# A change to a kernel

A Trainium2 kernel in raw Bass. Each change is traced through the code before it is run; then its result is given, and at the end why.

## The inputs

From the reference program:

~~~python
kernel_name = 'mk_early_fusion_d2_tok_img768_r4_1d703c'
~~~

The reference program's inputs, by name, type and shape:

~~~text
x: float32 [32, 3, 128, 128]
txt: float32 [32, 32, 192]
L0_tok_weight: float32 [192, 3, 16, 16]
L0_tok_move_bias: float32 [3]
L0_attn_Wq: float32 [192, 192]
L0_attn_bq: float32 [192]
L0_attn_Wk: float32 [192, 192]
L0_attn_bk: float32 [192]
L0_attn_Wv: float32 [192, 192]
L0_attn_bv: float32 [192]
L0_attn_Wo: float32 [192, 192]
L0_attn_bo: float32 [192]
L0_ffn_slots: float32 [64, 192]
L0_ffn_scale: float32 [64]
L0_ffn_fc1_weight: float32 [64, 192, 768]
L0_ffn_fc1_bias: float32 [64, 768]
L0_ffn_fc2_weight: float32 [64, 768, 192]
L0_ffn_fc2_bias: float32 [64, 192]
L0_ffn_norm_weight: float32 [192]
L1_attn_Wq: float32 [192, 192]
L1_attn_Wk: float32 [192, 192]
L1_attn_Wv: float32 [192, 192]
L1_ffn_Wr: float32 [192, 8]
L1_ffn_W1: float32 [8, 192, 768]
L1_ffn_b1: float32 [8, 768]
L1_ffn_W2: float32 [8, 768, 192]
L1_ffn_b2: float32 [8, 192]
~~~

## The kernel

This version passes the check below. Parts that the changes do not touch are left out, as marked.

~~~python
from contextlib import ExitStack
import itertools
import math
import numpy as np
import concourse.bass as bass
from concourse import mybir
F32 = mybir.dt.float32
BF16 = mybir.dt.bfloat16
F32R = mybir.dt.float32r
ALU = mybir.AluOpType
ACT = mybir.ActivationFunctionType
AX = mybir.AxisListType
B = 32
T_IMG, T_TXT = 64, 32
T = T_IMG + T_TXT
D = 192
HALF = D // 2
# ... lines 18 to 20 left out
NH, DH = 12, 16
HH = NH // 2
HPAD = 32
# ... lines 24 to 26 left out
def slot_rows():
    rows = np.arange(NS)
# ... lines 29 to 33 left out
NS = 64
# ... lines 35 to 42 left out
NU = 6
PER = 4
NE = 8
# ... lines 46 to 51 left out
NTOK = B * T
NX = 4
NPAIR = 2 * B
assert NTILES >= (2 * NTOK + NE * 127) // 128 and UNIT == SC * FC * D
EPS = 1e-5
UNROLL = 4
def item(eng, sem, b, per=1):
    eng.wait_ge(sem, b * per + per)
def reused(eng, sem, b, depth, per=1):
    if not isinstance(b, int) or b >= depth:
        eng.wait_ge(sem, b * per - (depth - 1) * per)
def steps(eng, n, stages, unroll=UNROLL, depth=UNROLL):
    last = max(lag for _, lag in stages)
    first = -(-(last + depth) // unroll) * unroll
    for t in range(first):
        for stage, lag in stages:
            if t >= lag:
                stage(t - lag, (t - lag) % unroll)
    end = n // unroll
    with eng.Fori(first // unroll, end) as j:
        for u in range(unroll):
            for stage, lag in stages:
                stage(j * unroll + (u - lag), (u - lag) % unroll)
    for t in range(end * unroll, n + last):
        for stage, lag in stages:
            if t - lag < n:
                stage(t - lag, (t - lag) % unroll)
def few_steps(n, stages, unroll=2):
    for t in range(n + max(lag for _, lag in stages)):
        for stage, lag in stages:
            if 0 <= t - lag < n:
                stage(t - lag, (t - lag) % unroll)
class Prog:
# ... lines 85 to 87 left out
    def phase_sem(self, name):
        s = self.nc.alloc_semaphore(name)
        self.live.append(s)
        return s
# ... lines 92 to 95 left out
def build(nc, A):
    with ExitStack() as ctx:
        g = Prog(nc)
        def sem(name):
            return ctx.enter_context(nc.semaphore(name))
        def sb(name, shape, dt=F32):
            return ctx.enter_context(nc.sbuf_tensor(name, shape, dt))
        g.ident = sb("ident", [128, 128])
# ... lines 104 to 107 left out
        g.stats = sb("stats", [T, B, 6])
        g.rstd = sb("rstd", [T, B])
        g.nmr = sb("nmr", [T, B])
        g.lnt = sb("lnt", [T, 4, B])
# ... lines 112 to 114 left out
        g.s_a1 = sem("s_a1")
# ... lines 116 to 125 left out
        psum = ctx.enter_context(nc.psum_tensor("psum", [128, 8, 512], F32))
        g.ps = psum
        with ExitStack() as lists:
            def small(name, shape):
                return lists.enter_context(nc.sbuf_tensor(name, shape, F32))
            with ExitStack() as layer0:
                def small0(name, shape):
                    return layer0.enter_context(nc.sbuf_tensor(name, shape, F32))
# ... lines 134 to 138 left out
                with ExitStack() as weights:
                    def weight(name, shape):
                        return weights.enter_context(nc.sbuf_tensor("a_" + name, shape, F32))
# ... lines 142 to 159 left out
def carve(whole, shapes):
    at = 0
    for rows, *rest in shapes:
        size = math.prod(rest)
        part = whole[0:rows, at:at + size]
# ... lines 165 to 167 left out
def layernorm_scale(eng_v, eng_s, g, s):
    st = g.stats
    mean, half_diff, var, sq = (g.lnt[:, i, :] for i in range(4))
    if eng_v is not None:
        v = eng_v
        v.tensor_tensor(mean, st[:, :, 1], st[:, :, 4], ALU.add).then_inc(s, 1)
        v.tensor_tensor(half_diff, st[:, :, 1], st[:, :, 4], ALU.subtract).then_inc(s, 1)
        v.tensor_tensor(var, st[:, :, 2], st[:, :, 5], ALU.add).then_inc(s, 1)
        v.wait_ge(s, 3)
        v.tensor_tensor(half_diff, half_diff, half_diff, ALU.mult).then_inc(s, 1)
        v.tensor_scalar(var, var, 1.0 / D, EPS, ALU.mult, ALU.add).then_inc(s, 1)
        v.wait_ge(s, 5)
        v.scalar_tensor_tensor(var, half_diff, 0.25, var, ALU.mult, ALU.add).then_inc(s, 1)
        v.wait_ge(s, 7)
        v.reciprocal(g.rstd[:, :], sq).then_inc(s, 1)
        v.wait_ge(s, 8)
        v.scalar_tensor_tensor(g.nmr[:, :], mean, -0.5, g.rstd[:, :], ALU.mult, ALU.mult).then_inc(s, 1)
        v.wait_ge(s, 9)
    if eng_s is not None:
        eng_s.wait_ge(s, 6)
        eng_s.activation(sq, var, ACT.Sqrt).then_inc(s, 1)
def expert_weights(nc, g, held):
    def halves(name, shape):
        return held.enter_context(nc.sbuf_tensor("w_" + name, shape, F32R))
# ... lines 192 to 214 left out
ORDER = use_order()
TURN = {unit: u for u, unit in enumerate(ORDER)}
def load_unit(sp, A, g, u):
    gr, part = ORDER[u]
# ... lines 219 to 240 left out
def attention0(nc, A, g):
    CH = 4
# ... lines 243 to 251 left out
    with ExitStack() as ctx:
        def sem(name):
            return g.phase_sem("a_" + name)
        def sb(name, shape, dt=F32):
            return ctx.enter_context(nc.sbuf_tensor("a_" + name, shape, dt))
        wqk, wv, wo, bo, hmask, sl, sl_scale = (
            g.a0[n] for n in ("wqk", "wv", "wo", "bo", "hmask", "sl", "sl_scale"))
        xn = sb("xn", [T, 2, D])
# ... lines 260 to 265 left out
        vv = last[0:T, n_p:n_p + n_vv].rearrange("p (i h d) -> p i h d", i=4, h=NH)
# ... lines 267 to 274 left out
        mx = sb("mx", [T, 2, NH])
# ... lines 276 to 278 left out
        spread = sb("spread", [T, 2, 2, CH])
# ... lines 280 to 282 left out
        cs = sb("cs", [T, 2, 3, CH])
# ... lines 284 to 286 left out
        x_raw, x_sign, w_raw, w_sign, ones, sf, move, keep = (
# ... lines 288 to 292 left out
        s_we, s_ones, s_wsign, s_wabs, s_sfps, s_sf = (
# ... lines 294 to 296 left out
        s_sign, s_row, s_edge, s_tile, s_out, s_est, s_lnv, s_lnl, s_lnr, s_nmr = (
# ... lines 298 to 300 left out
        s_xn, s_bo, s_xTp, s_xTs, s_qp, s_kp, s_vp, s_qs, s_ks, s_vs = (
            sem(n) for n in ("xn", "bo", "xTp", "xTs", "qp", "kp", "vp", "qs", "ks", "vs"))
        s_sc, s_mx, s_sub, s_exp, s_sum = (sem(n) for n in ("sc", "mx", "sub", "exp", "sum"))
        s_pTp, s_pTs, s_oTp, s_oTs, s_op, s_res, s_st, s_mv = (
            sem(n) for n in ("pTp", "pTs", "oTp", "oTs", "op", "res", "st", "mv"))
        s_sl, s_slT, s_mid, s_spread, s_ln = (sem(n) for n in ("sl", "slT", "mid", "spread", "ln"))
# ... lines 307 to 331 left out
        block = ctx.enter_context(nc.Block())
# ... lines 333 to 350 left out
        def _(sp):
            sp.dma_start(w_raw, A["tok_w"].rearrange("(k p) e -> p k e", p=128)).then_inc(s_we, 16)
            sp.dma_start(move, A["tok_move"]).then_inc(s_we, 16)
            sp.dma_start(keep, A["tok_keep"]).then_inc(s_we, 16)
            for c in range(NCH):
                sp.dma_start(x_raw[:, c, :, :],
                             A["x_patches"][:, :, c * CHT:(c + 1) * CHT].rearrange("k p n -> p k n")).then_inc(s_x[c], 16)
                sp.dma_start(g.h[T_IMG:T, of_part(c), :], A["txt"][of_part(c)].rearrange("b t d -> t b d")).then_inc(s_txt[c], 16)
                if c == 0:
                    sp.dma_start(g.ident[:, :], A["ident"]).then_inc(g.s_const, 16)
                    load_attention0(sp, A, g)
            sp.wait_ge(s_out, 2 * NCH * TPC)
            for n in range(NU - 1):
                load_unit(sp, A, g, n)
            sp.wait_ge(s_sc, B)
            sp.wait_ge(s_pTp, NG * B)
            sp.wait_ge(s_oTp, B)
            load_unit(sp, A, g, NU - 1)
        @block.gpsimd
        def _(pool):
# ... lines 371 to 386 left out
            def norm_input(b):
                pool.wait_ge(s_nmr, b // SPC + 1)
                if b >= 2:
                    pool.wait_ge(s_xTp, b - 1)
                pool.tensor_scalar(xn[:, b % 2, :], g.h[:, b, :], g.rstd[:, b:b + 1], g.nmr[:, b:b + 1],
                                   ALU.mult, ALU.add).then_inc(s_xn, 1)
# ... lines 393 to 430 left out
        def _(act):
# ... lines 432 to 436 left out
            def first_scale(c):
                part = g.lnt[:, 3, of_part(c)]
# ... lines 439 to 544 left out
        def _(v):
            def residual(b):
# ... lines 547 to 556 left out
            def subtract(b):
# ... lines 558 to 578 left out
            def spreads(q):
                rows = mv[:, chunk(q), :].rearrange("p b two -> p two b")[:, 1, :]
# ... lines 581 to 638 left out
            def first_spread(c):
                st = g.stats[:, of_part(c), :]
                mean, half_diff, var = (g.lnt[:, i, of_part(c)] for i in range(3))
# ... lines 642 to 647 left out
                v.tensor_scalar(var, var, 1.0 / D, EPS, ALU.mult, ALU.add).then_inc(s_lnv, 1)
                v.wait_ge(s_lnv, 6 * c + 5)
                v.scalar_tensor_tensor(var, half_diff, 0.25, var, ALU.mult, ALU.add).then_inc(s_lnv, 1)
            def first_shift(c):
                v.wait_ge(s_lnr, c + 1)
# ... lines 653 to 659 left out
            v.tensor_scalar(sl_n[:, 0:1], sl_n[:, 0:1], EPS * EPS, None, ALU.max).then_inc(s_sl, 1)
# ... lines 661 to 692 left out
        def _(pe):
# ... lines 694 to 701 left out
            pe.wait_ge(s_ones, 1)
# ... lines 703 to 718 left out
            def transposes(t):
                if t < B:
                    pe.wait_ge(s_xn, t + 1)
                if t >= LAG:
                    pe.wait_ge(s_u, t - LAG + 1)
                if t >= 2:
                    pe.wait_ge(s_vs, min(t - 1, B))
                if t >= 1:
                    pe.wait_ge(s_xTs, t)
# ... lines 728 to 734 left out
                mm.then_inc(s_xTp, 1)
            def project(bank, xk, m):
# ... lines 737 to 740 left out
            def project_q(b):
                pe.wait_ge(s_xTs, b + 1)
# ... lines 743 to 747 left out
            def project_kv(b):
# ... lines 749 to 752 left out
                pe.wait_ge(s_xTs, b + 2)
                pe.matmul(bank_v, xu[0:HALF, b % CH, 0, :], wv[0:HALF, 0, :], start=True, stop=False)
                pe.matmul(bank_v, xu[:, b % CH, 1, :], wv[:, 1, :], start=False, stop=True).then_inc(s_vp, 1)
            def score(b):
# ... lines 757 to 759 left out
                for hf in range(2):
                    for r in range(NG):
                        rows = slice(HPAD * r, HPAD * r + HPAD)
                        mm = pe.matmul(g.ps[0:T, 3 + r, 2 * hf * T:2 * (hf + 1) * T], qT[rows, b % 2, hf, :],
                                       kT[rows, b % 2, hf, :, :].rearrange("p a t -> p (a t)"), start=True, stop=True,
                                       tile_position=(HPAD * r, 0))
                mm.then_inc(s_sc, 1)
            def turn(r):
                def stage(b):
                    if r == 0:
                        pe.wait_ge(s_exp, b + 1)
# ... lines 771 to 778 left out
            def values(b):
                pe.wait_ge(s_vs, b + 1)
                pe.wait_ge(s_pTs, (b + 1) * NG)
                if b >= 1:
                    pe.wait_ge(s_res, b)
# ... lines 784 to 799 left out
            def products(q):
# ... lines 801 to 806 left out
                pe.wait_ge(s_xTs, q * CH + LAG + CH)
# ... lines 808 to 810 left out
            def last_product(b):
# ... lines 812 to 815 left out
                pe.wait_ge(s_xTs, b + LAG + 1)
# ... lines 817 to 862 left out
            for t in range(LAST + 1):
                of_batch(t, 4, values)
                of_batch(t, 2, score)
# ... lines 866 to 878 left out
                    last_product(B - 4)
                if t >= B + 2:
                    of_batch(t, LAG, last_product)
                of_chunk(t, 2 * CH + 3, turn_dispatch)
                of_batch(t, 3, turn(2))
                of_batch(t, 1, project_kv)
                if t < B + CH:
                    of_chunk(t, 2 * CH + 3, turn_combine)
                    of_chunk(t, 3 * CH + 2, gather)
                if t == B + CH:
                    gather(END - 1)
            gather(END)
            turn_combine(END)
def soft_moe(nc, A, g):
    with ExitStack() as ctx:
        def sb(name, shape, dt=F32):
            return ctx.enter_context(nc.sbuf_tensor("m_" + name, shape, dt))
# ... lines 896 to 902 stand in the diff
            return g.phase_sem("f_" + name)
        def sb(name, shape, dt=F32):
            return ctx.enter_context(nc.sbuf_tensor("f_" + name, shape, dt))
        NCK = 2 * FC
        N2 = F // 2
        hid = sb("hid", [128, 2, F])
        hT = sb("hT", [128, 2, NCK, 128])
        b1 = sb("b1", [128, NGR, NCK, SC])
        s_y2T = sem("y2T")
        s_b1, s_b2, s_h1, s_hid_a, s_hid_v, s_hTp, s_hb, s_gelu, s_y2p, s_y2s = (
            sem(n) for n in ("b1", "b2", "h1", "hid_a", "hid_v", "hTp", "hb", "gelu", "y2p", "y2s"))
        b_h = [[g.ps[:, 2 * n + r, 0:N2] for r in range(2)] for n in range(2)]
        b_hT = [g.ps[:, 4 + q, :] for q in range(3)]
        b_y = g.ps[:, 7, 0:2 * D].rearrange("p (m d) -> p m d", m=4)
        block = ctx.enter_context(nc.Block())
        @block.sync
        def _(sp):
            sp.dma_start(b1[:, :, :, :], A["slot_b1"].rearrange("p (g k c) -> p g k c", g=NGR, k=NCK)).then_inc(s_b1, 16)
            for quad in range(4):
                sp.dma_start(g.y2[32 * quad:32 * quad + 32, :, :], A["fc2_b"][quad].unsqueeze(0).broadcast_to(
                    [B, HALF, SH])).then_inc(s_b2, 16)
            for u in range(NU, NGR * PER):
                gr, part = ORDER[u - NU]
                if part < 2:
                    sp.wait_ge(s_h1, 2 * gr + 2)
                else:
                    sp.wait_ge(s_y2p, 2 * gr + part - 1)
                load_unit(sp, A, g, u)
            load_attention1(sp, A, g)
        @block.scalar
        def _(act):
            def evacuate(gr):
                for n in range(2):
                    act.wait_ge(s_h1, 2 * gr + n + 1)
                    if gr >= 1:
                        act.wait_ge(s_hTp, 3 * gr)
                    act.activation(hid[:, 0, n * N2:(n + 1) * N2], b_h[n][0], ACT.Copy).then_inc(s_hid_a, 1)
            def gelu(gr):
                for q in range(3):
                    act.wait_ge(s_hb, 3 * gr + q + 1)
                    piece = hT[:, gr % 2, 4 * q:4 * q + 4, :]
                    act.activation(piece, piece, ACT.Gelu).then_inc(s_gelu, 1)
            evacuate(0)
            for gr in range(NGR):
                gelu(gr)
                if gr + 1 < NGR:
                    evacuate(gr + 1)
        @block.vector
        def _(v):
            def evacuate(gr):
                for n in range(2):
                    v.wait_ge(s_h1, 2 * gr + n + 1)
                    if gr >= 1:
                        v.wait_ge(s_hTp, 3 * gr)
                    v.tensor_copy(hid[:, 1, n * N2:(n + 1) * N2], b_h[n][1]).then_inc(s_hid_v, 1)
            def add_bias(gr):
                for q in range(3):
                    v.wait_ge(s_hTp, 3 * gr + q + 1)
# ... lines 961 to 966 left out
            def y_copy(gr):
# ... lines 968 to 970 left out
                rows = g.y2[:, :, 4 * gr:4 * gr + 4].rearrange("p d s -> p s d")
                v.tensor_tensor(rows, b_y, rows, ALU.add).then_inc(s_y2s, 1)
# ... lines 973 to 980 left out
            v.transpose(g.y2T.rearrange("p d b -> p (d b)"), g.y2[:, :, :].rearrange("p d s -> p (d s)")).then_inc(s_y2T, 1)
        @block.tensor
        def _(pe):
# ... lines 984 to 987 left out
            def first(gr):
# ... lines 989 to 992 left out
                for n in range(2):
                    for k in range(KQ):
                        for c in range(SC):
                            for r in range(2):
                                rows = slice(64 * r, 64 * r + 64)
                                mm = pe.matmul(b_h[n][r][B * c:B * (c + 1), :], g.yT[rows, k, SC * gr + c, :],
                                               w1[c // 2][rows, c % 2, k, n * N2:(n + 1) * N2],
                                               start=(k == 0), stop=(k == KQ - 1), tile_position=(64 * r, B * c))
                    mm.then_inc(s_h1, 1)
            def turn(gr):
                pe.wait_ge(s_hid_a, 2 * gr + 2)
                pe.wait_ge(s_hid_v, 2 * gr + 2)
                for q in range(3):
                    if gr >= 1:
                        pe.wait_ge(s_hb, 3 * (gr - 1) + q + 1)
                    for m in range(4):
                        r, k = (4 * q + m) // FC, (4 * q + m) % FC
                        mm = pe.transpose(b_hT[q][:, 128 * m:128 * (m + 1)], hid[:, r, 128 * k:128 * (k + 1)], g.ident[:, :])
                    mm.then_inc(s_hTp, 1)
            def second(gr):
                for r in range(2):
                    w2 = landed(gr, 2 + r).rearrange("p (c k d) -> p c k d", c=SC, k=FC)
                    pe.wait_ge(s_gelu, 3 * gr + 2 + r)
                    if gr >= 1:
                        pe.wait_ge(s_y2s, gr)
                    for j in range(2):
                        for k in range(FC):
                            for quad in range(4):
                                c, half = 2 * j + quad % 2, quad // 2
                                mm = pe.matmul(b_y[32 * quad:32 * quad + 32, 2 * r + j, :],
                                               hT[:, gr % 2, FC * r + k, B * c:B * (c + 1)],
                                               w2[:, c, k, half * HALF:(half + 1) * HALF], start=(k == 0),
                                               stop=(k == FC - 1), tile_position=(0, 32 * quad))
                    mm.then_inc(s_y2p, 1)
            first(0)
            for gr in range(NGR):
                turn(gr)
# ... lines 1030 to 1067 stand in the diff
            return g.phase_sem("b_" + name)
# ... lines 1069 to 1075 stand in the diff
        rb = sb("rb", [T, 2, 2 * D])
        qkT = sb("qkT", [HALF, 2, 4, T])
        p = sb("p", [T, 2, T])
        pT = sb("pT", [T, 2, T])
        sc = sb("sc", [T, 4, 4])
# ... lines 1081 to 1091 stand in the diff
        b_v = g.ps[0:T, 2, 0:D]
        b_rT = g.ps[0:HALF, 3, 0:4 * T].rearrange("p (m t) -> p m t", m=4)
        b_sc = g.ps[0:T, 4, 0:T]
        b_pT = g.ps[0:T, 5, 0:T]
        b_o = g.ps[0:T, 6, 0:D]
        b_hT = g.ps[0:HALF, 7, 0:2 * T].rearrange("p (k t) -> p k t", k=2)
        b_g = g.ps[0:T, 7, 2 * T:2 * T + NE]
# ... lines 1099 to 1107 stand in the diff
            sp.dma_start(g.tokid[:, :], A["tokid"]).then_inc(g.s_rw, 16)
# ... lines 1109 to 1128 stand in the diff
                reused(v, s_pTp, b, 2)
                v.tensor_tensor(p[:, k, :], b_sc, mask[:, :], ALU.add).then_inc(s_msk, 1)
                item(v, s_msk, b)
                v.tensor_reduce(sc[:, i, 0:1], p[:, k, :], AX.X, ALU.max).then_inc(s_mx, 1)
                item(v, s_mx, b)
                v.tensor_scalar(sc[:, i, 1:2], sc[:, i, 0:1], -SCALE, None, ALU.mult).then_inc(s_nm, 1)
            def inverse(b, i):
                item(v, s_exp, b)
                v.reciprocal(sc[:, i, 3:4], sc[:, i, 2:3]).then_inc(s_rs, 1)
            def residual(b, i):
                item(v, s_rs, b)
                item(v, s_o, b)
                reused(v, s_hTp, b, 4)
                reused(v, s_keep, b, 4)
                v.scalar_tensor_tensor(hn[:, i, :].unsqueeze(1), b_o.unsqueeze(1), sc[:, i, 3:4], g.h[:, bass.ds(b, 1), :],
                                       ALU.mult, ALU.add).then_inc(s_res, 1)
            def statistics(b, i):
                item(v, s_res, b)
                v.bn_stats(g.stats[:, bass.ds(b, 1), :].rearrange("p a s -> p (a s)"), hn[:, i, :]).then_inc(s_st, 1)
# ... lines 1148 to 1162 stand in the diff
            def add_parts(b, i):
                k = i % 2
                item(pool, s_ra, b)
                pool.tensor_tensor(ra[:, k, :], ra[:, k, :], rb[:, k, :], ALU.add).then_inc(s_rot, 1)
            def split_low(b, i):
                n = b - SPLIT_AT
                if 0 <= n < len(g.pieces):
                    _, full, hi, lo = g.pieces[n]
                    pool.wait_ge(g.s_hi, n + 1)
                    pool.tensor_tensor(lo, full, hi.bitcast(F32), ALU.subtract).then_inc(g.s_lo, 1)
            few_steps(B, [(keep, 5), (add_parts, 2), (split_low, 1)], UNROLL)
        @block.scalar
        def _(act):
            def x_copy(b, i):
                item(act, s_xTp, b)
                reused(act, s_v, b, 2)
                act.activation(xT[:, i % 2, :, :], b_x, ACT.Copy).then_inc(s_xTs, 1)
            def r_copy(b, i):
                item(act, s_rTp, b)
                reused(act, s_sc, b, 2)
                act.activation(qkT[:, i % 2, :, :], b_rT, ACT.Copy).then_inc(s_rTs, 1)
            def p_copy(b, i):
                item(act, s_pTp, b)
                reused(act, s_o, b, 2)
                act.activation(pT[:, i % 2, :], b_pT, ACT.Copy).then_inc(s_pTs, 1)
# ... lines 1188 to 1194 stand in the diff
                act.activation(p[:, i % 2, :], p[:, i % 2, :], ACT.Exp, scale=SCALE, bias=sc[:, i, 1:2],
                               accum_out=sc[:, i, 2:3]).then_inc(s_exp, 1)
            def h_copy(b, i):
                item(act, s_hTp, b)
                reused(act, s_gp, b, 2)
                act.activation(hT[:, i % 2, :, :], b_hT, ACT.Copy).then_inc(s_hTs, 1)
            def split_high(b, i):
                n = b - SPLIT_AT
                if n == 0:
                    act.wait_ge(g.s_e, 16)
                if 0 <= n < len(g.pieces):
                    _, full, hi, _ = g.pieces[n]
                    act.activation(hi, full, ACT.Copy).then_inc(g.s_hi, 1)
            def tail_top(b, i):
                n = b - SPLIT_AT
                if 0 <= n < len(g.pieces) and g.pieces[n][0]:
# ... lines 1211 to 1216 stand in the diff
            layernorm_scale(None, act, g, s_ln)
        @block.tensor
        def _(pe):
# ... lines 1220 to 1232 stand in the diff
                reused(pe, s_rTs, b, 1)
                for m in range(4):
                    mm = pe.transpose(b_rT[:, m, :], ra[:, i % 2, m * HALF:(m + 1) * HALF], g.ident[0:T, 0:T])
                mm.then_inc(s_rTp, 1)
            def transpose_p(b, i):
                item(pe, s_exp, b)
                reused(pe, s_pTs, b, 1)
                pe.transpose(b_pT, p[:, i % 2, :], g.ident[0:T, 0:T]).then_inc(s_pTp, 1)
            def project(b, i):
                item(pe, s_xTs, b)
                reused(pe, s_ra, b, 1)
                for k in range(2):
                    mm = pe.matmul(b_qk, xT[:, i % 2, k, :], wqkv[:, k, 0:2 * D], start=(k == 0), stop=(k == 1))
                mm.then_inc(s_qk, 1)
            def project_v(b, i):
                reused(pe, s_vs, b, 1)
                for k in range(2):
                    mm = pe.matmul(b_v, xT[:, i % 2, k, :], wqkv[:, k, 2 * D:3 * D], start=(k == 0), stop=(k == 1))
                mm.then_inc(s_v, 1)
            def score(b, i):
                item(pe, s_rTs, b)
                reused(pe, s_msk, b, 1)
                for k in range(2):
                    mm = pe.matmul(b_sc, qkT[:, i % 2, k, :], qkT[:, i % 2, 2 + k, :], start=(k == 0), stop=(k == 1))
                mm.then_inc(s_sc, 1)
            def attend(b, i):
                item(pe, s_pTs, b)
                item(pe, s_vs, b)
                reused(pe, s_res, b, 1)
                pe.matmul(b_o, pT[:, i % 2, :], vv[:, i, :], start=True, stop=True).then_inc(s_o, 1)
            def turn_h(b, i):
                item(pe, s_res, b)
                reused(pe, s_hTs, b, 1)
                reused(pe, s_gs, b, 1)
                for k in range(2):
                    mm = pe.transpose(b_hT[:, k, :], hn[:, i, k * HALF:(k + 1) * HALF], g.ident[0:T, 0:T])
                mm.then_inc(s_hTp, 1)
            def gate(b, i):
                item(pe, s_hTs, b)
# ... lines 1272 to 1280 stand in the diff
            return g.phase_sem("r1_" + name)
        def sb(name, shape, dt=F32):
            return ctx.enter_context(nc.sbuf_tensor("r1_" + name, shape, dt))
        iota, padrow, before, tokid = g.iota, g.padrow, g.before, g.tokid
        ones = sb("ones", [T, 256])
        m = sb("m", [T, 2, B])
        ex = sb("ex", [T, B])
        c = sb("c", [T, 2, B])
        key, oh, both, cnt, cum, zero, tef, lst = carve(g.late, (
            [T, B, NE], [T, 2, B, NE], [T, B, NE], [T, NE, B], [T, NE, B], [128, DX], [T, NTILES], [128, 2, NTILES]))
        lg2 = cum[:, :, :].rearrange("p e b -> p (e b)").rearrange("p (b e) -> p b e", e=NE)
        pos = cum
        e8 = sb("e8", [T, 6, NE])
        place = sb("place", [T, 2, B])
        tile = sb("tile", [T, 2, B])
        row = sb("row", [T, 2, B])
        NP = 8
        PART = NPAIR // NP
        b1s = sb("b1s", [128, NE * F // 128])
        b1_hi = sb("b1_hi", [128, NE * F // 128], F32R)
        b1_lo = sb("b1_lo", [128, NE * F // 128], F32R)
        s_b1, s_b1h, s_b1l = sem("b1"), sem("b1h"), sem("b1l")
        ohp = sb("ohp", [T, 2, PART, 128], F32R)
        info = sb("info", [T, 2, PART, 4, NTILES], F32R)
        c_hi = sb("c_hi", [T, 2, B], F32R)
        c_lo = sb("c_lo", [T, 2, B], F32R)
        tge = sb("tge", [T, NTILES, NE])
        s_h, s_zero, s_norm, s_tab = (sem(n) for n in ("h", "zero", "norm", "tab"))
        s_ones, s_v, s_d, s_ex, s_both, s_pre, s_occ, s_info, s_ohp, s_part, s_chi, s_clo, s_list = (
            sem(n) for n in ("ones", "v", "d", "ex", "both", "pre", "occ", "info", "ohp", "part", "chi", "clo", "list"))
# ... lines 1311 to 1314 left out
        block = ctx.enter_context(nc.Block())
        @block.sync
        def _(sp):
            sp.dma_start(A["out"][0:NTOK, :].rearrange("(b t) d -> t b d", t=T), g.h[:, :, :]).then_inc(s_h, 16)
            sp.dma_start(b1s[:, :], A["moe_b1"].rearrange("e (q f) -> (e q) f", f=NE * F // 128)).then_inc(s_b1, 16)
            sp.wait_ge(s_zero, 1)
            sp.dma_start(A["out"][NTOK:NTOK + 128, :], zero[:, 0:D]).then_inc(s_tab, 16)
            sp.dma_start(A["xtab"][NTOK:NTOK + 128, :], zero[:, :]).then_inc(s_tab, 16)
            rows = A["xtab"][0:NTOK, :].rearrange("(b t) d -> t b d", t=T)
            for q in range(4):
                sp.wait_ge(s_norm, (q + 1) * B // 4)
                part = slice(q * B // 4, (q + 1) * B // 4)
                sp.dma_start(rows[:, part, 0:D], g.h[:, part, :]).then_inc(s_tab, 16)
                sp.dma_start(rows[:, part, D:DX], g.h[:, part, 2 * 64:D]).then_inc(s_tab, 16)
            sp.wait_ge(s_tab, 10 * 16)
            sp.wait_ge(g.s_b1r, 32)
        @block.gpsimd
        def _(pool):
            pool.memset(ones[:, :], 1.0).then_inc(s_ones, 1)
            pool.memset(zero[:, :], 0.0).then_inc(s_zero, 1)
            pool.wait_ge(s_b1h, 1)
            pool.tensor_tensor(b1_lo[:, :], b1s[:, :], b1_hi[:, :].bitcast(F32), ALU.subtract).then_inc(s_b1l, 1)
            pool.wait_ge(s_b1l, 1)
            pool.wait_ge(g.s_lo, len(g.pieces))
            pool.wait_ge(g.s_top, sum(p[0] for p in g.pieces))
            for i, row in enumerate((b1_hi, b1_lo)):
                pool.dma_start(g.b1_rows[i:i + 1, :].rearrange("a (p f) -> a p f", p=128), row[:, :]).then_inc(g.s_b1r, 16)
            pool.wait_ge(s_clo, 1)
            half = NP // 2
            for q in range(NP):
                pool.wait_ge(s_occ, q + 1)
                occ = info[:, q % 2, :, 0, :].bitcast(F32)
                cols = slice(PART * (q % half), PART * (q % half) + PART)
                pool.tensor_tensor(info[:, q % 2, :, 1, :], occ, tokid[:, cols].unsqueeze(2).broadcast_to([T, PART, NTILES]),
                                   ALU.mult).then_inc(s_info, 1)
                pool.tensor_tensor(info[:, q % 2, :, 3, :], occ, c_lo[:, q // half, cols].bitcast(F32).unsqueeze(
                    2).broadcast_to([T, PART, NTILES]), ALU.mult).then_inc(s_info, 1)
        @block.scalar
        def _(act):
            act.wait_ge(s_d, 1)
            act.activation(ex[:, :], ex[:, :], ACT.Exp).then_inc(s_ex, 1)
            act.wait_ge(s_b1, 16)
            act.activation(b1_hi[:, :], b1s[:, :], ACT.Copy).then_inc(s_b1h, 1)
            act.wait_ge(s_h, 16)
            with act.Fori(0, B // UNROLL) as j:
                for i in range(UNROLL):
                    hb = g.h[:, bass.ds(j * UNROLL + i, 1), :]
                    act.activation(hb, hb, ACT.Identity, scale=g.rstd[:, bass.ds(j * UNROLL + i, 1)],
                                   bias=g.nmr[:, bass.ds(j * UNROLL + i, 1)]).then_inc(s_norm, 1)
            act.wait_ge(s_tab, 10 * 16)
            for _, full, hi, _ in g.late_pieces:
                act.activation(hi, full, ACT.Copy).then_inc(g.s_hi, 1)
        @block.vector
        def _(v):
            done = [0]
            def link(ins):
                done[0] += 1
                ins.then_inc(s_v, 1)
                v.wait_ge(s_v, done[0])
# ... lines 1374 to 1376 left out
            v.wait_ge(s_ones, 1)
# ... lines 1378 to 1391 left out
            v.tensor_tensor(ex[:, :], m[:, 1, :], m[:, 0, :], ALU.subtract).then_inc(s_d, 1)
# ... lines 1393 to 1426 left out
            v.tensor_tensor(c_lo[:, :, :], c[:, :, :], c_hi[:, :, :].bitcast(F32), ALU.subtract).then_inc(s_clo, 1)
# ... lines 1428 to 1449 left out
        def _(pe):
            pe.wait_ge(s_both, 1)
            flat = both[:, :, :].rearrange("p b e -> p e b")
            pe.matmul(b_intra, before[:, :], flat, start=True, stop=True)
            pe.matmul(b_cnt, ones[:, 0:T], flat, start=True, stop=True).then_inc(s_pre, 1)
            for q in range(NP):
                pe.wait_ge(s_ohp, 2 * q + 2)
                pe.wait_ge(s_info, 2 * q + 2)
                for j in range(PART):
                    mm = pe.matmul(b_list, ohp[:, q % 2, j, :], info[:, q % 2, j, :, :], start=(q == 0 and j == 0),
                                   stop=(q == NP - 1 and j == PART - 1))
                mm.then_inc(s_list if q == NP - 1 else s_part, 1)
def expert_tiles(nc, A, g):
    with ExitStack() as ctx:
        def sem(name):
            return g.phase_sem("x_" + name)
        def sb(name, shape, dt=F32):
            return ctx.enter_context(nc.sbuf_tensor("x_" + name, shape, dt))
# ... lines 1468 to 1477 left out
        (s_b2, s_mem, s_one, s_lo_v, s_sum, s_xTp, s_xh, s_xl, s_h1, s_r0, s_r1, s_hTp, s_hh, s_hl, s_y, s_ya, s_ys) = (
            sem(n) for n in ("b2", "mem", "one", "lo_v", "sum", "xTp", "xh", "xl", "h1", "r0", "r1", "hTp", "hh", "hl", "y", "ya",
                             "ys"))
        s_x, s_add = g.s_x, g.s_add
        b_x = g.ps[:, 0, 0:256].rearrange("p (k t) -> p k t", k=2)
# ... lines 1483 to 1488 left out
        block = ctx.enter_context(nc.Block())
        @block.sync
        def _(sp):
            sp.dma_start(b2[:, :, :], A["moe_b2"].unsqueeze(0).broadcast_to([128, NE, D])).then_inc(s_b2, 16)
        @block.gpsimd
        def _(pool):
# ... lines 1495 to 1498 left out
            for t in range(NTILES + 4):
                if t < NTILES:
                    if t >= NX:
                        pool.wait_ge(s_xTp, t - NX + 1)
# ... lines 1503 to 1505 left out
                if t == NX - 1:
                    for n in on_pool:
                        pool.wait_ge(g.s_hi, n_early + n + 1)
                        _, full, hi, lo = g.late_pieces[n]
                        pool.tensor_tensor(lo, full, hi.bitcast(F32), ALU.subtract).then_inc(g.s_lo, 1)
# ... lines 1511 to 1520 left out
        def _(act):
            def x_copy(i, u):
                item(act, s_xTp, i)
                reused(act, s_h1, i, 1, 2)
                act.activation(x_hi[:, :, :], b_x, ACT.Copy).then_inc(s_xh, 1)
            def relu(i, u):
                reused(act, s_hTp, i, 1, 2)
                act.wait_ge(s_h1, i * 2 + 1)
                act.activation(hid[:, 0:N2], b_h[0], ACT.Relu).then_inc(s_r0, 1)
            def turn_copy(i, u):
                reused(act, s_y, i, 1)
                for n in range(2):
                    act.wait_ge(s_hTp, i * 2 + n + 1)
                    act.activation(h_hi[:, 3 * n:3 * n + 3, :], b_hT[n], ACT.Copy).then_inc(s_hh, 1)
            def weigh(i, u):
                item(act, s_ya, i)
                act.activation(ys[:, u % 2, :], ys[:, u % 2, :], ACT.Copy,
                               scale=g.cw[:, bass.ds(i, 1)]).then_inc(s_ys, 1)
            steps(act, NTILES, [(relu, 1), (x_copy, 0), (turn_copy, 1), (weigh, 2)])
        @block.vector
        def _(v):
            for n in on_vector:
                v.wait_ge(g.s_hi, n_early + n + 1)
                _, full, hi, lo = g.late_pieces[n]
# ... lines 1545 to 1571 left out
        def _(pe):
# ... lines 1573 to 1624 left out
def lay_out(i):
# ... lines 1626 to 1646 left out
    rows = slot_rows()
# ... lines 1648 to 1656 left out
    cos, sin = np.cos(angle).astype(np.float32), np.sin(angle).astype(np.float32)
# ... lines 1658 to 1678 left out
def declare(nc, arrays):
    A = {k: nc.dram_tensor(f"in_{k}", v.shape, mybir.dt.from_np(v.dtype), kind="ExternalInput").ap()
         for k, v in arrays.items()}
    A["out"] = nc.dram_tensor("out_h", (NTOK + 128, D), F32, kind="ExternalOutput").ap()
    A["xtab"] = nc.dram_tensor("xtab", (NTOK + 128, DX), F32, kind="Internal").ap()
# ... lines 1684 to 1692 left out
~~~

## The check

Each version is built for the chip and then run in the instruction-level simulator with its race detector on. The run must end, and the outputs must be finite and agree with the reference within bounds. A version can fail by a data race, a semaphore race, a deadlock, NaN or inf, wrong values, a read of memory that it has not written, or a refusal by the build. The simulator fills memory that was never written with NaN and refuses most reads of bytes that still belong to an earlier tile.

## Change 1, to the kernel above

~~~diff
--- before.py
+++ after.py
@@ -896,7 +896,6 @@
         g.y2 = sb("y2", [128, HALF, SH])
         g.y2T = g.ring[2][:, 0:B * HALF].rearrange("p (d b) -> p d b", b=B)
         slot_ffn(nc, A, g)
-        combine(nc, A, g)
 def slot_ffn(nc, A, g):
     with ExitStack() as ctx:
         def sem(name):
@@ -1030,38 +1029,6 @@
                 if gr + 1 < NGR:
                     first(gr + 1)
                 second(gr)
-def combine(nc, A, g):
-    NB = 4
-    with ExitStack() as ctx:
-        def sem(name):
-            return g.phase_sem("c_" + name)
-        s_mm, s_res, s_st, s_ln = (sem(n) for n in ("mm", "res", "st", "ln"))
-        block = ctx.enter_context(nc.Block())
-        @block.tensor
-        def _(pe):
-            for b in range(B):
-                if b >= NB:
-                    pe.wait_ge(s_res, b - NB + 1)
-                for half in range(2):
-                    rows = slice(NS * half, NS * half + NS)
-                    mm = pe.matmul(g.ps[0:T, 2 * (b % NB) + half, 0:HALF], g.combT[rows, b, :], g.y2T[rows, :, b],
-                                   start=True, stop=True, tile_position=(NS * half, 0))
-                mm.then_inc(s_mm, 1)
-        @block.vector
-        def _(v):
-            for b in range(B + 1):
-                if b < B:
-                    v.wait_ge(s_mm, b + 1)
-                    two = g.h[:, b, :].rearrange("p (two d) -> p two d", two=2)
-                    v.tensor_tensor(two, g.ps[0:T, 2 * (b % NB):2 * (b % NB) + 2, 0:HALF], two, ALU.add).then_inc(s_res, 1)
-                if b >= 1:
-                    v.wait_ge(s_res, b)
-                    v.bn_stats(g.stats[:, b - 1, :], g.h[:, b - 1, :]).then_inc(s_st, 1)
-            v.wait_ge(s_st, B)
-            layernorm_scale(v, None, g, s_ln)
-        @block.scalar
-        def _(act):
-            layernorm_scale(None, act, g, s_ln)
 def attention1(nc, A, g):
     with ExitStack() as ctx:
         def sem(name):
@@ -1069,7 +1036,7 @@
         def sb(name, shape, dt=F32):
             return ctx.enter_context(nc.sbuf_tensor("b_" + name, shape, dt))
         wqkv, cos, sin, nsin, mask, wr = (g.a1[n] for n in ("wqkv", "cos", "sin", "nsin", "mask", "wr"))
-        xn = sb("xn", [T, 2, D])
+        means = sb("means", [HALF, 3 * D])
         xT = sb("xT", [HALF, 2, 2, T])
         vv = sb("vv", [T, 4, D])
         ra = sb("ra", [T, 2, 2 * D])
@@ -1081,11 +1048,11 @@
         hn = sb("hn", [T, 4, D])
         hT = sb("hT", [HALF, 2, 2, T])
         ones = sb("ones", [HALF, T])
-        s_keep, s_hTp, s_hTs, s_gp, s_gs, s_ones, s_cs = (
-            sem(n) for n in ("keep", "hTp", "hTs", "gp", "gs", "ones", "cs"))
-        (s_xn, s_xTp, s_xTs, s_qk, s_v, s_vs, s_ra, s_rot, s_rTp, s_rTs, s_sc, s_msk, s_mx, s_nm, s_exp, s_rs,
+        s_keep, s_hTp, s_hTs, s_gp, s_gs, s_ones = (
+            sem(n) for n in ("keep", "hTp", "hTs", "gp", "gs", "ones"))
+        (s_xTp, s_xTs, s_qk, s_v, s_vs, s_ra, s_rot, s_rTp, s_rTs, s_sc, s_msk, s_mx, s_nm, s_exp, s_rs,
          s_pTp, s_pTs, s_o, s_res, s_st, s_ln) = (sem(n) for n in (
-             "xn", "xTp", "xTs", "qk", "v", "vs", "ra", "rot", "rTp", "rTs", "sc", "msk", "mx", "nm", "exp", "rs",
+             "xTp", "xTs", "qk", "v", "vs", "ra", "rot", "rTp", "rTs", "sc", "msk", "mx", "nm", "exp", "rs",
              "pTp", "pTs", "o", "res", "st", "ln"))
         b_x = g.ps[0:HALF, 0, 0:2 * T].rearrange("p (k t) -> p k t", k=2)
         b_qk = g.ps[0:T, 1, 0:2 * D]
@@ -1099,9 +1066,16 @@
         b_cs = g.ps[0:T, 7, 2 * T + NE:2 * T + 2 * NE]
         SCALE = D ** -0.5
         SPLIT_AT = 8
+        NB = 3
+        PART = 8
+        s_cmm, s_cres, s_cst, s_lnv, s_lnl, s_lnr, s_meanp, s_means, s_wc = (
+            sem(n) for n in ("cmm", "cres", "cst", "lnv", "lnl", "lnr", "meanp", "means", "wc"))
+        b_mqk = g.ps[0:HALF, 6, 0:2 * D]
+        b_mv = g.ps[0:HALF, 7, 2 * T + 2 * NE:2 * T + 2 * NE + D]
         block = ctx.enter_context(nc.Block())
         @block.sync
         def _(sp):
+            sp.wait_ge(s_cmm, B)
             sp.dma_start(g.iota[:, :], A["iota"]).then_inc(g.s_rw, 16)
             sp.dma_start(g.padrow[:, :], A["padrow"]).then_inc(g.s_rw, 16)
             sp.dma_start(g.before[:, :], A["before"]).then_inc(g.s_rw, 16)
@@ -1109,20 +1083,35 @@
             sp.dma_start(g.flat[:, 0:NW], A["moe_w"]).then_inc(g.s_e, 16)
         @block.vector
         def _(v):
-            v.wait_ge(g.s_a1, 6 * 16)
-            def norm_input(b, i):
-                reused(v, s_xTp, b, 2)
-                v.tensor_scalar(xn[:, i % 2, :].unsqueeze(1), g.h[:, bass.ds(b, 1), :], g.rstd[:, bass.ds(b, 1)],
-                                g.nmr[:, bass.ds(b, 1)], ALU.mult, ALU.add).then_inc(s_xn, 1)
+            def add_slots(b):
+                v.wait_ge(s_cmm, b + 1)
+                two = g.h[:, b, :].rearrange("p (two d) -> p two d", two=2)
+                v.tensor_tensor(two, g.ps[0:T, 2 * (b % NB):2 * (b % NB) + 2, 0:HALF], two, ALU.add).then_inc(s_cres, 1)
+            def spread(b):
+                v.wait_ge(s_cres, b + 1)
+                v.bn_stats(g.stats[:, b, :], g.h[:, b, :]).then_inc(s_cst, 1)
+            def variance(c):
+                part = slice(c * PART, (c + 1) * PART)
+                st = g.stats[:, part, :]
+                half_diff, var = (g.lnt[:, n, part] for n in (1, 2))
+                v.wait_ge(s_cst, PART * (c + 1))
+                v.tensor_tensor(half_diff, st[:, :, 1], st[:, :, 4], ALU.subtract).then_inc(s_lnv, 1)
+                v.tensor_tensor(var, st[:, :, 2], st[:, :, 5], ALU.add).then_inc(s_lnv, 1)
+                v.wait_ge(s_lnv, 5 * c + 2)
+                v.tensor_tensor(half_diff, half_diff, half_diff, ALU.mult).then_inc(s_lnv, 1)
+                v.tensor_scalar(var, var, 1.0 / D, EPS, ALU.mult, ALU.add).then_inc(s_lnv, 1)
+                v.wait_ge(s_lnv, 5 * c + 4)
+                v.scalar_tensor_tensor(var, half_diff, 0.25, var, ALU.mult, ALU.add).then_inc(s_lnv, 1)
             def rotate(b, i):
                 k = i % 2
                 item(v, s_qk, b)
                 reused(v, s_rTp, b, 2)
                 pair = b_qk.rearrange("p (n two) -> p n two", two=2)
                 out = rb[:, k, :].rearrange("p (n two) -> p n two", two=2)
-                v.tensor_tensor(ra[:, k, :], b_qk, cos[:, :], ALU.mult)
-                v.tensor_tensor(out[:, :, 0], pair[:, :, 1], nsin[:, :], ALU.mult)
-                v.tensor_tensor(out[:, :, 1], pair[:, :, 0], sin[:, :], ALU.mult).then_inc(s_ra, 1)
+                scale = g.rstd[:, bass.ds(b, 1)]
+                v.scalar_tensor_tensor(ra[:, k, :], b_qk, scale, cos[:, :], ALU.mult, ALU.mult)
+                v.scalar_tensor_tensor(out[:, :, 0], pair[:, :, 1], scale, nsin[:, :], ALU.mult, ALU.mult)
+                v.scalar_tensor_tensor(out[:, :, 1], pair[:, :, 0], scale, sin[:, :], ALU.mult, ALU.mult).then_inc(s_ra, 1)
             def soften(b, i):
                 k = i % 2
                 item(v, s_sc, b)
@@ -1148,15 +1137,25 @@
             def gate_copy(b, i):
                 item(v, s_gp, b)
                 v.tensor_copy(g.lg[:, bass.ds(b, 1), :], b_g.unsqueeze(1)).then_inc(s_gs, 1)
-            v.wait_ge(s_cs, 1)
-            v.tensor_copy(g.colsum[:, :], b_cs).then_inc(s_cs, 1)
-            steps(v, B, [(residual, 5), (norm_input, 0), (gate_copy, 7), (statistics, 5), (inverse, 4), (rotate, 2),
-                         (soften, 3)])
+            for b in range(B + 1):
+                if b < B:
+                    add_slots(b)
+                if b >= 1:
+                    spread(b - 1)
+                    if b % PART == 0:
+                        variance(b // PART - 1)
+            v.wait_ge(g.s_a1, 6 * 16)
+            v.wait_ge(s_lnr, B // PART)
+            steps(v, B, [(residual, 5), (gate_copy, 7), (statistics, 5), (inverse, 4), (rotate, 2), (soften, 3)])
             v.wait_ge(s_st, B)
             layernorm_scale(v, None, g, s_ln)
         @block.gpsimd
         def _(pool):
             pool.memset(ones[:, :], 1.0).then_inc(s_ones, 1)
+            pool.wait_ge(s_means, 3)
+            pool.wait_ge(s_meanp, 2)
+            for k in range(2):
+                pool.tensor_tensor(wqkv[:, k, :], wqkv[:, k, :], means[:, :], ALU.subtract).then_inc(s_wc, 1)
             def keep(b, i):
                 item(pool, s_res, b)
                 pool.tensor_copy(g.h[:, bass.ds(b, 1), :], hn[:, i, :].unsqueeze(1)).then_inc(s_keep, 1)
@@ -1188,7 +1187,7 @@
             def v_copy(b, i):
                 item(act, s_v, b)
                 reused(act, s_o, b, 4)
-                act.activation(vv[:, i, :], b_v, ACT.Copy).then_inc(s_vs, 1)
+                act.activation(vv[:, i, :], b_v, ACT.Copy, scale=g.rstd[:, bass.ds(b, 1)]).then_inc(s_vs, 1)
             def exponent(b, i):
                 item(act, s_nm, b)
                 reused(act, s_res, b, 4)
@@ -1211,6 +1210,19 @@
                     _, _, hi, lo = g.pieces[n]
                     act.wait_ge(g.s_lo, n + 1)
                     act.activation(lo[0:64], hi[0:64].bitcast(F32), ACT.Copy).then_inc(g.s_top, 1)
+            act.preload_act_table_set("natural_log_exp_and_others")
+            act.wait_ge(s_meanp, 2)
+            act.activation(g.colsum[:, :], b_cs, ACT.Copy).then_inc(s_means, 1)
+            act.activation(means[:, 0:2 * D], b_mqk, ACT.Copy, scale=1.0 / D).then_inc(s_means, 1)
+            act.activation(means[:, 2 * D:], b_mv, ACT.Copy, scale=1.0 / D).then_inc(s_means, 1)
+            for c in range(B // PART):
+                part = slice(c * PART, (c + 1) * PART)
+                act.wait_ge(s_lnv, 5 * c + 5)
+                act.activation(g.lnt[:, 3, part], g.lnt[:, 2, part], ACT.Ln).then_inc(s_lnl, 1)
+                act.wait_ge(s_lnl, c + 1)
+                act.activation(g.rstd[:, part], g.lnt[:, 3, part], ACT.Exp, scale=-0.5).then_inc(s_lnr, 1)
+            act.wait_ge(s_lnr, B // PART)
+            act.wait_ge(s_cmm, B)
             few_steps(B, [(x_copy, 1), (r_copy, 3), (p_copy, 4), (h_copy, 6), (v_copy, 2), (exponent, 3), (split_high, 0),
                           (tail_top, 3)],
                       UNROLL)
@@ -1220,13 +1232,26 @@
             pe.wait_ge(g.s_a1, 6 * 16)
             pe.wait_ge(s_ones, 1)
             for k in range(2):
-                mm = pe.matmul(b_cs, ones[:, :], wr[:, k, :], start=(k == 0), stop=(k == 1))
-            mm.then_inc(s_cs, 1)
+                pe.matmul(b_cs, ones[:, :], wr[:, k, :], start=(k == 0), stop=(k == 1))
+            for k in range(2):
+                mm = pe.matmul(b_mqk, ones[:, :], wqkv[:, k, 0:2 * D], start=(k == 0), stop=(k == 1))
+            mm.then_inc(s_meanp, 1)
+            for k in range(2):
+                mm = pe.matmul(b_mv, ones[:, :], wqkv[:, k, 2 * D:], start=(k == 0), stop=(k == 1))
+            mm.then_inc(s_meanp, 1)
+            for b in range(B):
+                if b >= NB:
+                    pe.wait_ge(s_cres, b - NB + 1)
+                for half in range(2):
+                    rows = slice(NS * half, NS * half + NS)
+                    mm = pe.matmul(g.ps[0:T, 2 * (b % NB) + half, 0:HALF], g.combT[rows, b, :], g.y2T[rows, :, b],
+                                   start=True, stop=True, tile_position=(NS * half, 0))
+                mm.then_inc(s_cmm, 1)
             def transpose_x(b, i):
-                item(pe, s_xn, b)
+                item(pe, s_cres, b)
                 reused(pe, s_xTs, b, 1)
                 for k in range(2):
-                    mm = pe.transpose(b_x[:, k, :], xn[:, i % 2, k * HALF:(k + 1) * HALF], g.ident[0:T, 0:T])
+                    mm = pe.transpose(b_x[:, k, :], g.h[:, b, k * HALF:(k + 1) * HALF], g.ident[0:T, 0:T])
                 mm.then_inc(s_xTp, 1)
             def transpose_qk(b, i):
                 item(pe, s_rot, b)
@@ -1272,9 +1297,11 @@
                 for k in range(2):
                     mm = pe.matmul(b_g, hT[:, i % 2, k, :], wr[:, k, :], start=(k == 0), stop=(k == 1))
                 mm.then_inc(s_gp, 1)
-            pe.wait_ge(s_cs, 2)
-            steps(pe, B, [(gate, 7), (transpose_x, 1), (project, 2), (transpose_qk, 3), (transpose_p, 4), (turn_h, 6),
-                          (project_v, 2), (score, 3), (attend, 4)])
+            pe.wait_ge(s_cres, B)
+            pe.wait_ge(s_means, 3)
+            pe.wait_ge(s_wc, 2)
+            few_steps(B, [(gate, 7), (transpose_x, 1), (project, 2), (transpose_qk, 3), (transpose_p, 4), (turn_h, 6),
+                              (project_v, 2), (score, 3), (attend, 4)], UNROLL)
 def route(nc, A, g):
     with ExitStack() as ctx:
         def sem(name):
~~~

### Trace

1. The diff, hunk by hunk.
 - `soft_moe` loses `combine(nc, A, g)`, and the function goes: semaphores `c_mm/res/st/ln`, PSUM banks 0-7 by pairs, its `layernorm_scale`.
 - `attention1` buffers: `xn` [T,2,D] goes, `means` [HALF,3*D] comes. `s_cs` and `s_xn` go.
 - New: `NB = 3`, `PART = 8`, nine semaphores, `b_mqk` (bank 6, columns 0:384), `b_mv` (bank 7, columns 208:400).
 - Sync: `sp.wait_ge(s_cmm, B)` before its loads.
 - Vector: `norm_input` goes; `add_slots`, `spread`, `variance` come; `rotate` takes `g.rstd` as a pointer scalar; the `b_cs` copy leaves.
 - Pool: centres `wqkv` in place.
 - Scalar: `v_copy` scaled; table preload, `colsum`, `means`, Ln and Exp added.
 - Tensor: column sums, the combine loop, `transpose_x` from `g.h`, `few_steps` for `steps`.

2. Does the algebra still give the normalised projection? The old input was (h - mean)·rstd. The new code subtracts from each weight column its mean over all 192 rows: `ones` as stationary operand sums both k halves, and ACT scales by `1.0 / D`. Then h @ (W - 1·colmean) equals (h - mean(h)) @ W. The factor rstd is per token, which is the partition of `b_qk` and `b_v`. It enters all three `rotate` instructions and `v_copy` through `scale=g.rstd[...]`. q, k and v each get it once, so the values match.

3. Is rstd right? `variance` forms diff², then `var/D + EPS`, then `half_diff*0.25 + var`, the same formula as `layernorm_scale`. ACT gives exp(-0.5·ln var). The mean is no longer needed before the end, and `nmr` is rewritten by the final `layernorm_scale(v, ...)`. Closed by `ACT.Exp, scale=-0.5`.

4. Counts for `s_lnv`: per chunk 2 + 2 + 1 = 5 increments. Chunk 0 waits 2, 4; ACT waits 5. Chunk 3 waits 17, 19; ACT waits 20. `variance(b // PART - 1)` fires at b = 8, 16, 24, 32, giving chunks 0 to 3, and waits `s_cst` 8, 16, 24, 32, after `spread(7)`, ..., `spread(31)`. `s_lnr` reaches 4 = B // PART, which both ACT and Vector await before using `g.rstd`. Every same-engine read-after-write has a wait, as the Trainium skill's Vector page demands. Closed.

5. PSUM banks in the combine loop. `2 * (b % NB) + half`: b = 0 banks 0,1; b = 1 banks 2,3; b = 2 banks 4,5; b = 3 banks 0,1 after `s_cres >= 1`; b = 31 (31 % 3 = 1) banks 2,3 after `s_cres >= 29`, which is b = 28, the previous user of that pair. Vector reads b after `s_cmm >= b + 1`. Banks 6 and 7 are outside the loop, so ACT's reads of `b_cs`, `b_mqk`, `b_mv` meet no combine write.

6. Could ACT read bank 7 while PE still writes `b_mv`? The `b_cs` matmuls have no increment now, but ACT waits `s_meanp, 2`, whose second increment rides on the last `b_mv` matmul. The PSUM page of the Trainium skill says MATMULs complete in program order, so `b_cs` is complete as well. The `start=True` of `b_mv` clears bank 7's bits but not its data, and the `b_cs` group was already closed. Columns: `b_cs` ends at 208, where `b_mv` begins; 400 is below 512.

7. When does the attention pipeline first touch these banks? `transpose_x` writes bank 0; before it PE waits `s_cres, B`, so Vector has read all pairs. Banks 6 and 7 (`b_o`, `b_hT`, `b_g`) follow `s_means, 3`. Closed.

8. Weights. Pool overwrites `wqkv` after `s_meanp >= 2` (PE's reads of the raw weights are done) and `s_means >= 3` (`means` fully written: 384 + 192 = 576 columns on 96 partitions). PE waits `s_wc, 2`. Pool never waits `g.s_a1`, but PE did before the increment that Pool awaits. Operands are SBUF only, legal for Pool.

9. Does the new read of `g.h` by `transpose_x` race? It follows `s_cres >= b + 1`. Pool's `keep` later overwrites `g.h[b]`, after `s_res` of b, which needs `s_o` of b, issued on PE well after the transpose of b. `residual` only reads. `x_copy` still uses `reused(act, s_v, b, 2)`. Closed.

10. Deadlock? PE: `s_a1`, `s_ones`, sums, combine, then `s_cres`, `s_means`, `s_wc`. Vector needs only `s_cmm` until its loop ends, then `s_lnr`, from ACT. ACT needs `s_meanp`, `s_lnv`, `s_cmm`. Pool needs ACT and PE. Sync waits `s_cmm`. No cycle. `few_steps(..., UNROLL)` keeps `i = b % 4` and the same lags; with integer b, `reused` skips only b < depth. `s_cs` and `s_xn` had waits on Vector and PE; all are removed with their increments.

11. New operands: `scalar_tensor_tensor` takes one PSUM tensor (`b_qk`), an SBUF tensor and an SBUF pointer; one PSUM input is within the rule. All start at partition 0. `ACT.Copy` with a pointer scale stands already in `weigh`. `preload_act_table_set` has no other printed use, so its existence rests on the builder.

12. Lifetimes: does anything overwrite `g.combT` or `g.y2T` now that combine runs inside `attention1`? `g.y2T` lies in `g.ring[2]`, not in the `m_` allocations. The incoming `moe_w` load to `g.flat` now waits `s_cmm, B`; `split_high` waits `g.s_e` after that. The `load_attention1` loads had no wait against the old combine either: they were issued in `slot_ffn`. `g.combT` is filled during `attention0`, so it is not an allocation of `soft_moe`. The lines that allocate it and the lines of `build` that close `layer0` are left out. If its scope ended before `attention1`, early writes of `ones` and `means` could land on it; that is not shown.

13. Space: 1536 bytes leave and 2304 come, 768 more; the total cannot be formed.

14. Final statistics: Vector's last `layernorm_scale` rewrites `lnt` and `g.rstd` after `s_st >= 32`, which follows every `attend`, hence every `v_copy` that read `g.rstd`; its own `rotate` reads precede the last `statistics`, whose increment that wait counts. ACT's `sq` write to `lnt[:, 3]` follows its own awaited Exp. No hazard.

15. Weighing: values, counts, banks and waits all close. The riskiest new access is PE's read of `g.combT` and `g.y2T` in the later phase; for `y2T`, `sp.wait_ge(s_cmm, B)` closes it, while the scope of `combT` remains unseen. No printed line yields a fault, so the forecast is a pass, with the unseen scope and space as the remaining doubt.

Verdict before the run: it passes the check (chance of passing: 69 in 100).

### Result

The version passed the check. It also gave the right result on a Trainium2 chip.

## Why change 1 passed

A near version failed with a data race:

~~~text
PsumBankConflict: PSUM bank conflict (core 0): Activation READ(psum) and the earlier PE WRITE(psum) both use PSUM bank 7, partitions 0-31, and nothing orders them: the earlier instruction is PE instruction #3214 and engine Activation is only synchronized with PE instructions through #3212.
Prior Instruction I-8485 :  PE Matmult out=[dt.float32@psum_set+3792:[[4096, 96], [1, 192]]] in=[dt.float32@late_set+960:[[2032, 96], [1, 192]], dt.float32@b_ones_set:[[96, 96], [1, 96]]] start_tensor_calc=False stop_tensor_calc=True tile_size=(128, 128) tile_position=(0, 0)  update:S[b_meanp]++1
[cut]
~~~

From that version to this one:

~~~diff
--- before.py
+++ after.py
@@ -1212,8 +1212,7 @@
                     act.activation(lo[0:64], hi[0:64].bitcast(F32), ACT.Copy).then_inc(g.s_top, 1)
             act.preload_act_table_set("natural_log_exp_and_others")
-            act.wait_ge(s_meanp, 1)
+            act.wait_ge(s_meanp, 2)
             act.activation(g.colsum[:, :], b_cs, ACT.Copy).then_inc(s_means, 1)
             act.activation(means[:, 0:2 * D], b_mqk, ACT.Copy, scale=1.0 / D).then_inc(s_means, 1)
-            act.wait_ge(s_meanp, 2)
             act.activation(means[:, 2 * D:], b_mv, ACT.Copy, scale=1.0 / D).then_inc(s_means, 1)
             for c in range(B // PART):
~~~

The riskiest place is PSUM bank 7, which holds both `b_cs` (columns 200:208) and `b_mv` (columns 208:400). PE increments `s_meanp` first after the `b_mqk` matmuls and again after the last `b_mv` matmul. `act.wait_ge(s_meanp, 2)` now precedes Activation's read of `b_cs`, so both `b_mv` writes are complete by then.

The near version read `b_cs` after only `act.wait_ge(s_meanp, 1)`. The message fits: the write at `psum_set+3792` is 7 × 512 + 208, the start of `b_mv`; it has `stop_tensor_calc=True` and updates `b_meanp`. Activation was synchronized only through #3212, likely the `b_mqk` matmul that carries the first increment. The printed part of the message does not show the reading instruction, but between its two waits on `s_meanp` Activation reads only `b_cs` in bank 7 and `b_mqk` in bank 6, so it is the `g.colsum` copy.

The columns are disjoint, but the rule is per bank and partition quadrant. The message states it, and the Trainium skill's PSUM page agrees that a PE write against a ScalarE read collides even on disjoint columns. The passing version's simulator run and chip run both succeeded; no chip run of the near version is shown.

The trace in hindsight. The forecast was right. Step 6 decided it: it asked whether Activation reads bank 7 while PE writes `b_mv` and closed it with `act.wait_ge(s_meanp, 2)`.

Step 10 is false in "Vector needs only `s_cmm` until its loop ends": Vector also waits on its own `s_cres`, `s_cst` and `s_lnv`, and on `g.s_a1` before `s_lnr`. No cycle follows.

Step 12 rests on left-out lines for `combT` being "filled during `attention0`", and step 15's closing of `y2T` by the sync wait rests on unprinted addresses. The pass settles the doubts about `combT`'s scope, the space total and the builder's acceptance of `preload_act_table_set` for this version.

To carry over. When two matmul results share a PSUM bank and partition quadrant in disjoint columns, and the later matmul does not wait for the reader of the first, check that this reader waits for the last matmul into that bank, not just for its own data.
